# A change to a kernel

A Trainium2 kernel in raw Bass. Each change is traced through the code before it is run; then its result is given, and at the end why.

## The inputs

The reference program's inputs, by name, type and shape:

~~~text
x: float32 [64, 128, 256]
ctx_1024: float32 [64, 128, 256]
L0_xattn_igate_w: float32 [8, 768]
L0_xattn_igate_b: float32 [8]
L0_xattn_fgate_w: float32 [8, 768]
L0_xattn_fgate_b: float32 [8]
L0_xattn_ln_scale: float32 [256]
L0_ffn_w1: float32 [1024, 256]
L0_ffn_conv_w: float32 [1024, 1, 3]
L0_ffn_conv_b: float32 [1024]
L0_ffn_w2: float32 [256, 1024]
~~~

## The kernel

This version passes the check below. Parts that the changes do not touch are left out, as marked.

~~~python
from contextlib import ExitStack
import concourse.bass as bass
from concourse import mybir
ALU = mybir.AluOpType
ACT = mybir.ActivationFunctionType
AX = mybir.AxisListType
F32 = mybir.dt.float32
BF16 = mybir.dt.bfloat16
F16 = mybir.dt.float16
P = 128
HEADS = 8
SEQS = 4
MAGIC = 1.5 * 2.0 ** 23
MASKED = -1e30
LN_EPS = 1e-5
# ... lines 16 to 22 stand in the diff
    def inc(self, instruction):
        instruction.then_inc(self.sem, 1)
        self.n += 1
    def value(self):
        return self.base + self.n
    def enter(self, base):
        self.base, self.n = base, 0
# ... lines 30 to 32 left out
def build_program(nc, x, ctx_in, igate_w, igate_b, fgate_w, fgate_b, ln_scale, w1, conv_w, conv_b, w2, out):
    B, S, D = x.shape
    DH = D // HEADS
    HID = w1.shape[0]
    KC = D // P
    HC = HID // P
    GROUPS = B // SEQS
    ROWS = HEADS * SEQS
    GATES = 2 * HEADS
    TOK = SEQS * S
    PARTS = 3
    PH = PARTS * HEADS
    assert S == P and DH == 32 and TOK == 512 and HC == 8 and ROWS == 32
    with ExitStack() as stack:
        def sb(name, shape, dt):
            return stack.enter_context(nc.sbuf_tensor(name, shape, dt))
        def sem(name):
            return stack.enter_context(nc.semaphore(name))
        ident_f = sb("ident_f", [P, P], F32)
        ident_b = sb("ident_b", [P, P], BF16)
        ident_h = sb("ident_h", [P, P], F16)
# ... lines 54 to 61 stand in the diff
        w1t = sb("w1t", [P, KC, HID], F16)
        w2t = sb("w2t", [P, HC, D], F16)
        w_abs = sb("w_abs", [P, 2, HC], F32)
        w_abs1 = sb("w_abs1", [P, 2], F32)
        w_mean = sb("w_mean", [P, 2], F32)
        w_scale = sb("w_scale", [P, 2], F32)
        conv_raw = sb("conv_raw", [P, HC, 3], F32)
# ... lines 69 to 74 stand in the diff
        ve1 = sb("ve1", [P, SEQS], F32)
# ... lines 76 to 81 stand in the diff
        zmin = sb("zmin", [ROWS, S], F32)
        softp = sb("softp", [ROWS, S], F32)
        csum = sb("csum", [ROWS, S], F32)
# ... lines 85 to 91 left out
        exp_l = sb("exp_l", [2 * PH, SEQS, S], BF16)
        exp_r = sb("exp_r", [2 * PH, SEQS, HEADS, S], BF16)
        floor_t = sb("floor_t", [P, HEADS, SEQS], F32)
        decay = sb("decay", [P, 2, 2, 4 * S], F32)
        cmat = sb("cmat", [P, 2, 2, 4, S], F32)
        rowabs = sb("rowabs", [P, HEADS], F32)
        norm = sb("norm", [P, HEADS], F32)
        rnorm = sb("rnorm", [P, HEADS], F32)
        hcell = sb("hcell", [P, SEQS, D], F32)
        st2 = sb("st2", [P, SEQS, 6], F32)
# ... lines 102 to 108 stand in the diff
        mv3 = sb("mv3", [P, SEQS, 2], F32)
        ve3 = sb("ve3", [P, SEQS], F32)
        rs3 = sb("rs3", [P, SEQS], F32)
        xn3 = sb("xn3", [P, SEQS, D], F32)
# ... lines 113 to 117 left out
        xt = sb("xt", [P, 2 * KC, TOK], F16)
        hid = sb("hid", [P, HC, TOK], F32)
        absm = sb("absm", [P, 2, TOK], F32)
        mx4 = sb("mx4", [P, SEQS], F32)
        deq4 = sb("deq4", [P, SEQS], F32)
        q4 = sb("q4", [P, SEQS], F32)
        out4 = sb("out4", [P, SEQS], F32)
        q4_rows = sb("q4_rows", [P, TOK], F32)
# ... lines 126 to 133 stand in the diff
        consts = sem("consts")
        w_sum = sem("w_sum")
        w_tot = sem("w_tot")
        w_q = sem("w_q")
        w_tr = sem("w_tr")
# ... lines 139 to 144 stand in the diff
        qk_psum = sem("qk_psum")
        qk_ready = sem("qk_ready")
# ... lines 147 to 153 left out
        split_in = sem("split_in")
# ... lines 155 to 158 left out
        decayed = sem("decayed")
        scores = sem("scores")
        cmat_ready = sem("cmat_ready")
        cell_psum = sem("cell_psum")
        cell_ready = sem("cell_ready")
        stats2 = sem("stats2")
        rstd2 = sem("rstd2")
        mid_ready = sem("mid_ready")
        mid_kept = sem("mid_kept")
# ... lines 168 to 173 left out
        xt_psum = sem("xt_psum")
        xt_ready = sem("xt_ready")
        hid_psum = sem("hid_psum")
        mid_tap = sem("mid_tap")
        conv_done = sem("conv_done")
# ... lines 179 to 183 left out
        scale_rows = sem("scale_rows")
        scaled4 = sem("scaled4")
        rounded = sem("rounded")
# ... lines 187 to 189 left out
        dve_step = Count(sem("dve_step"))
        act_step = Count(sem("act_step"))
        pool_step = Count(sem("pool_step"))
# ... lines 193 to 196 left out
        def _(sp):
            def hold(s, value):
                wait_apart(sp, s, value, passed)
            sp.dma_start(gate_raw[0:HEADS, :], igate_w).then_inc(const_in, 16)
            sp.dma_start(gate_raw[HEADS:GATES, :], fgate_w).then_inc(const_in, 16)
            with nc.allow_non_contiguous_dma(reason="biases and taps, once"):
                for j, b in enumerate((igate_b, fgate_b)):
                    sp.dma_start(gate_bias[:, j:j + 1],
                                 bass.AP(b.tensor, 0, [[1, HEADS], [0, SEQS], [1, 1]])).then_inc(const_in, 16)
                sp.dma_start(conv_raw[:], conv_w.rearrange("(c p) a k -> p c (a k)", p=P)).then_inc(const_in, 16)
                sp.dma_start(conv_bias[:], conv_b.rearrange("(c p) -> p c", p=P)).then_inc(const_in, 16)
            sp.dma_start(ln_row[:], bass.AP(ln_scale.tensor, 0, [[0, P], [1, D]])).then_inc(const_in, 16)
            sp.dma_start(w_raw[:, 0, :].rearrange("p (c d) -> p c d", c=HC),
# ... lines 210 to 223 stand in the diff
                    hold(split_in, 16 * (1 + HEADS) * g)
                for kind in range(2):
                    sp.dma_start(parts_dram[kind].rearrange("a h b s -> (h b) a s"),
                                 split[kind * ROWS:(kind + 1) * ROWS]).then_inc(split_out, 16)
                hold(split_out, 32 * g + 32)
# ... lines 229 to 248 stand in the diff
            def setup():
                pe.wait_ge(consts, 1)
# ... lines 251 to 258 left out
                for w in range(2):
                    for c in range(HC * KC // 4):
# ... lines 261 to 263 left out
                        for q in range(4):
                            k = 4 * c + q
                            mm = pe.transpose(dst[:, q * P:(q + 1) * P], w_tern[:, w, k * P:(k + 1) * P], ident_h[:])
                        mm.then_inc(w_tr, 1)
# ... lines 268 to 285 stand in the diff
                    pe.wait_ge(decayed, 2 * SEQS * g)
                for c in range(2 * KC):
                    mm = pe.matmul(b_dec[:, i * GATES:(i + 1) * GATES], qk[:, i, c, :], gate_wt[:, c, :],
# ... lines 289 to 291 left out
            def turn_gates(g):
                pe.wait_ge(gates_ready, g + 1)
                for kind in range(2):
                    mm = pe.transpose(b_aux[0:ROWS, kind * S:(kind + 1) * S], gates[:, kind].rearrange("p h b -> p (h b)"),
                                      ident_f[:])
                mm.then_inc(gates_t, 1)
# ... lines 298 to 342 stand in the diff
                        k = a * KC + c
                        mm = pe.transpose(dst[:, k * S:(k + 1) * S], halves[:, i, a, c * P:(c + 1) * P], ident_h[:])
                mm.then_inc(xt_psum, 1)
# ... lines 346 to 367 stand in the diff
                    pe.wait_ge(rounded, HC * g + HC)
                    if nxt is not None:
                        pe.wait_ge(floor_done, nxt + 1)
                if i:
                    pe.wait_ge(result, SEQS * g + i)
                for c in range(HC):
# ... lines 374 to 438 stand in the diff
                act.wait_ge(act_step.sem, act_step.value())
                act.activation(softp[:], softp[:], ACT.Ln, bias=1.0).then_inc(softp_ready, 1)
            def floor_of(g):
                act.wait_ge(split_ready, g + 1)
                act.activation(floor_exp[:], floor_log[:], ACT.Exp).then_inc(floor_ready, 1)
            def keep(g, i):
                act.wait_ge(mid_ready, SEQS * g + i + 1)
                act.activation(x_mid[:, bass.ds(g * SEQS + i, 1), :].rearrange("p a d -> p (a d)"), mid[:, i, :],
                               ACT.Copy).then_inc(mid_kept, 1)
            def decays(g, i):
                for k in range(2):
# ... lines 450 to 456 stand in the diff
                act.wait_ge(deq_ready, SEQS * g + i + 1)
                act.activation(halves[:, i, 0, :], xn3[:, i, :], ACT.Copy).then_inc(high_ready, 1)
            def copy_xt(g, i):
                act.wait_ge(xt_psum, SEQS * g + i + 1)
                act.activation(xt[:, :, i * S:(i + 1) * S],
                               b_tr[:].bitcast(F16)[:, 0:2 * D].rearrange("p (c s) -> p c s", c=2 * KC),
# ... lines 463 to 526 stand in the diff
                for t in (ident_f, ident_b, ident_h):
                    pool.affine_select(out=t[:], in_=t[:], compare_op=ALU.not_equal, fill=1.0, base=0,
                                       pattern=[[-1, P]], channel_multiplier=1)
                pool.affine_select(out=mask[:], in_=mask[:], compare_op=ALU.is_ge, fill=MASKED, base=0,
# ... lines 531 to 539 stand in the diff
                return pool.tensor_tensor(rs[:, lo:lo + n], ve[:, lo:lo + n], half_neg[:, 0:n], ALU.pow)
            def rstd_x(g):
                wait_apart(pool, stats1, g + 1, passed)
                rstd(mv1, ve1, rs1, 0, SEQS).then_inc(rstd1, 1)
            def rstd_cell(g, p):
                wait_apart(pool, stats2, 2 * g + p + 1, passed)
                rstd(mv2, ve2, rs2, 2 * p, 2).then_inc(rstd2, 1)
            def norm_mid(g, p):
                wait_apart(pool, stats3, 2 * g + p + 1, passed)
                step(rstd(mv3, ve3, rs3, 2 * p, 2))
                for i in (2 * p, 2 * p + 1):
                    last = pool.tensor_scalar(xn3[:, i, :], mid[:, i, :], mv3[:, i, 0:1], rs3[:, i:i + 1], ALU.subtract, ALU.mult)
                last.then_inc(normed3, 1)
            def quantise_mid(g, p):
                wait_apart(pool, scale3, 2 * g + p + 1, passed)
                for i in (2 * p, 2 * p + 1):
                    step(pool.tensor_scalar(xn3[:, i, :], xn3[:, i, :], q3[:, i:i + 1], MAGIC, ALU.mult, ALU.add))
                    pool.tensor_scalar(xn3[:, i, :], xn3[:, i, :], -MAGIC, deq3[:, i:i + 1],
                                       ALU.add, ALU.mult).then_inc(deq_ready, 1)
            def scale_hidden(g, c):
# ... lines 560 to 593 stand in the diff
                dve_step.inc(ins)
                dve.wait_ge(dve_step.sem, dve_step.value())
# ... lines 596 to 633 left out
            def norm_x(g):
                dve.wait_ge(rstd1, g + 1)
                for i in range(SEQS):
                    dve.tensor_scalar(xn1[:, i, :], x_in[:, i, :], mv1[:, i, 0:1], rs1[:, i:i + 1],
                                      ALU.subtract, ALU.mult).then_inc(normed1, 1)
            def copy_gates(g):
                dve.wait_ge(gates_psum, g + 1)
                dve.tensor_copy(gates[:].rearrange("p k h b -> p (k h) b"),
                                b_dec[:, 0:SEQS * GATES].rearrange("p (b k) -> p k b", b=SEQS)).then_inc(gates_ready, 1)
# ... lines 643 to 664 left out
            def floor_rows(g):
                dve.wait_ge(floor_tp, g + 1)
                dve.tensor_scalar(floor_t[:].rearrange("p h b -> p (h b)"), b_aux[:, 0:ROWS], CELL_EPS, None,
                                  ALU.add).then_inc(floor_done, 1)
                dve.wait_ge(floor_done, g + 1)
            def weigh(g, i):
                for k in range(2):
                    dve.wait_ge(scores, 2 * SEQS * g + 2 * i + k + 1)
# ... lines 673 to 684 stand in the diff
                o = b_out[:].rearrange("p (h e) -> p h e", h=HEADS)
                step(dve.tensor_reduce(rowabs[:], o[:, :, DH:DH + 1], AX.X, ALU.max, apply_absolute_value=True))
# ... lines 687 to 695 left out
                if i % 2:
                    ins.then_inc(stats2, 1)
            def row(g, i):
                return x_mid[:, bass.ds(g * SEQS + i, 1), :].rearrange("p a d -> p (a d)")
# ... lines 700 to 711 stand in the diff
                dve_step.inc(ins)
                wait_apart(dve, dve_step.sem, dve_step.value(), passed)
                for i in (2 * p, 2 * p + 1):
                    ins = dve.bn_aggr(mv3[:, i, :], st3[:, i, :])
                ins.then_inc(stats3, 1)
            def max_mid(g, p):
# ... lines 718 to 721 left out
                step(dve.reciprocal(inv3[:, lo:hi], deq3[:, lo:hi]))
                dve.tensor_scalar(q3[:, lo:hi], inv3[:, lo:hi], XSCALE, None, ALU.mult).then_inc(scale3, 1)
# ... lines 724 to 735 stand in the diff
                dve.wait_ge(silu_done, HC * g + 4 * half + 4)
                ins = dve.tensor_reduce(absm[:, half, :], hid[:, 4 * half:4 * half + 4, :].rearrange("p c n -> p n c"),
                                        AX.X, ALU.max, apply_absolute_value=True)
                if half:
                    step(ins)
# ... lines 741 to 747 stand in the diff
            def round_hidden(g, c):
                dve.wait_ge(scaled4, HC * g + c + 1)
                dve.tensor_scalar(hq[:, c, :], hid[:, c, :], MAGIC, MAGIC, ALU.add, ALU.subtract).then_inc(rounded, 1)
            def finish(g, i):
                if i == 0:
                    dve.wait_ge(mid_kept, SEQS * (g + 1))
# ... lines 754 to 827 stand in the diff
    import concourse.bacc as bacc
    from concourse.bass_utils import run_bass_kernel_spmd
# ... lines 830 to 833 left out
    arrays, args = {}, []
    for name, a in given:
        a = np.ascontiguousarray(a)
        arrays[f"in_{name}"] = a
        args.append(nc.dram_tensor(f"in_{name}", a.shape, mybir.dt.from_np(a.dtype), kind="ExternalInput").ap())
# ... lines 839 to 842 left out
~~~

## The check

Each version is built for the chip and then run in the instruction-level simulator with its race detector on. The run must end, and the outputs must be finite and agree with the reference within bounds. A version can fail by a data race, a semaphore race, a deadlock, NaN or inf, wrong values, a read of memory that it has not written, or a refusal by the build. The simulator fills memory that was never written with NaN and refuses most reads of bytes that still belong to an earlier tile.

## Change 1, to the kernel above

~~~diff
--- before.py
+++ after.py
@@ -16,7 +16,6 @@
 CELL_EPS = 1e-6
 TINY = 1e-5
 XSCALE = 1024.0
-SLOT_HEAD = [0, 4, 1, 5, 2, 6, 3, 7]
 class Count:
     def __init__(self, sem):
         self.sem, self.base, self.n = sem, 0, 0
@@ -54,8 +53,6 @@
         ones_f = sb("ones_f", [P, P], F32)
         mask = sb("mask", [P, 4, P], BF16)
         half_neg = sb("half_neg", [P, SEQS], F32)
-        gate_raw = sb("gate_raw", [GATES, 3 * D], F32)
-        gate_qc = sb("gate_qc", [GATES, 2 * D], F32)
         gate_wt = sb("gate_wt", [P, 2 * KC, GATES], F32)
         gate_bias = sb("gate_bias", [ROWS, 2], F32)
         ln_row = sb("ln_row", [P, D], F32)
@@ -69,6 +66,8 @@
         tap = sb("tap", [P, HC, 3], F32)
         conv_bias = sb("conv_bias", [P, HC], F32)
         x_in = sb("x_in", [P, SEQS, D], F32)
+        ctx_rows = sb("ctx_rows", [P, SEQS, D], F32)
+        x_res = sb("x_res", [P, SEQS, D], F32)
         vals = sb("vals", [P, SEQS * D + DH], F32)
         st1 = sb("st1", [P, SEQS, 6], F32)
         mv1 = sb("mv1", [P, SEQS, 2], F32)
@@ -76,6 +75,7 @@
         rs1 = sb("rs1", [P, SEQS], F32)
         xn1 = sb("xn1", [P, SEQS, D], F32)
         qk = sb("qk", [P, SEQS, 2 * KC, S], F32)
+        q_heads = sb("q_heads", [P, SEQS, KC, 4, S], F32)
         gates = sb("gates", [P, 2, HEADS, SEQS], F32)
         zf = sb("zf", [ROWS, S], F32)
         zneg = sb("zneg", [ROWS, S], F32)
@@ -102,7 +102,6 @@
         mv2 = sb("mv2", [P, SEQS, 2], F32)
         ve2 = sb("ve2", [P, SEQS], F32)
         rs2 = sb("rs2", [P, SEQS], F32)
-        scaled = sb("scaled", [P, SEQS, D], F32)
         mid = sb("mid", [P, SEQS, D], F32)
         x_mid = sb("x_mid", [P, B, D], F32)
         st3 = sb("st3", [P, SEQS, 6], F32)
@@ -126,8 +125,11 @@
         hq = sb("hq", [P, HC, TOK], F16)
         w_raw = hid[:].rearrange("p (w c) n -> p w (c n)", w=2)
         w_tern = hq[:].rearrange("p (w c) n -> p w (c n)", w=2)
+        gate_raw = xn3[0:GATES].rearrange("p b d -> p (b d)")[:, 0:3 * D]
+        gate_qc = mid[0:GATES].rearrange("p b d -> p (b d)")[:, 0:2 * D]
         bank = [stack.enter_context(nc.psum_tensor(f"bank{i}", [P, 512], F32)) for i in range(4, 8)]
-        ring = stack.enter_context(nc.psum_tensor("ring", [P, 4, 512], F32))
+        b_hid = stack.enter_context(nc.psum_tensor("hidden", [P, 2, 512], F32))
+        b_score = stack.enter_context(nc.psum_tensor("score", [P, 2, 512], F32))
         b_dec, b_aux, b_out, b_tr = bank
         parts_dram = nc.dram_tensor("gate_parts", [2, PARTS, HEADS, SEQS, S], BF16, kind="Internal").ap()
         const_in = sem("const_in")
@@ -139,6 +141,7 @@
         w_ev = sem("w_ev")
         x_landed = sem("x_landed")
         ctx_landed = sem("ctx_landed")
+        kept = sem("kept")
         stats1 = sem("stats1")
         rstd1 = sem("rstd1")
         normed1 = sem("normed1")
@@ -210,14 +213,22 @@
                          w1.rearrange("(c p) d -> p c d", p=P)).then_inc(const_in, 16)
             sp.dma_start(w_raw[:, 1, :].rearrange("p (c d) -> p c d", c=KC),
                          w2.rearrange("(c p) d -> p c d", p=P)).then_inc(const_in, 16)
+            def keep(g):
+                if type(g) is not int or g > 0:
+                    hold(mid_ready, SEQS * g)
+                hold(x_landed, 16 * g + 16)
+                sp.dma_start(x_res[:], x_in[:]).then_inc(kept, 16)
+                if type(g) is not int or g > 0:
+                    hold(cell_psum, SEQS * g)
+                hold(ctx_landed, 16 * g + 16)
+                sp.dma_start(vals[:, 0:SEQS * D], ctx_rows[:].rearrange("p b d -> p (b d)")).then_inc(kept, 16)
             def load(g):
                 if type(g) is not int or g > 0:
-                    hold(mid_ready, SEQS * g)
+                    hold(kept, 32 * g)
+                    hold(normed1, SEQS * g)
+                    hold(qk_psum, SEQS * g)
                 sp.dma_start(x_in[:], x[bass.ds(g * SEQS, SEQS)].rearrange("b s d -> s b d")).then_inc(x_landed, 16)
-                if type(g) is not int or g > 0:
-                    hold(cell_psum, SEQS * g)
-                sp.dma_start(vals[:, 0:SEQS * D].rearrange("p (b d) -> p b d", b=SEQS),
-                             ctx_in[bass.ds(g * SEQS, SEQS)].rearrange("b s d -> s b d")).then_inc(ctx_landed, 16)
+                sp.dma_start(ctx_rows[:], ctx_in[bass.ds(g * SEQS, SEQS)].rearrange("b s d -> s b d")).then_inc(ctx_landed, 16)
             def relayout(g):
                 hold(split_ready, g + 1)
                 if type(g) is not int or g > 0:
@@ -229,20 +240,31 @@
                 if type(g) is not int or g > 0:
                     hold(exponent, 2 * SEQS * g)
                 sp.dma_start(exp_l[0:PH], parts_dram[0].rearrange("a h b s -> (a h) b s")).then_inc(split_in, 16)
-                for j, h in enumerate(SLOT_HEAD):
-                    sp.dma_start(exp_r[PH + h:2 * PH:HEADS, :, j, :], parts_dram[1][:, h]).then_inc(split_in, 16)
+                for h in range(HEADS):
+                    sp.dma_start(exp_r[PH + h:2 * PH:HEADS, :, h, :], parts_dram[1][:, h]).then_inc(split_in, 16)
             def store(g):
                 hold(result, SEQS * g + SEQS)
                 sp.dma_start(out[bass.ds(g * SEQS, SEQS)].rearrange("b s d -> s b d"),
                              x_mid[:, bass.ds(g * SEQS, SEQS), :]).then_inc(stored, 16)
+            def body(last, f, a2, a1):
+                if a2 is not None:
+                    keep(a2)
+                if a1 is not None:
+                    load(a1)
+                if last is not None:
+                    store(last)
+                if a1 is not None:
+                    relayout(a1)
             load(0)
             sp.wait_ge(consts, 1)
             relayout(0)
-            with sp.Fori(0, GROUPS - 1) as g:
-                load(g + 1)
-                relayout(g + 1)
-                store(g)
-            store(GROUPS - 1)
+            body(None, None, 0, 1)
+            body(None, 0, 1, 2)
+            with sp.Fori(1, GROUPS - 2) as g:
+                body(g - 1, g, g + 1, g + 2)
+            body(GROUPS - 3, GROUPS - 2, GROUPS - 1, None)
+            body(GROUPS - 2, GROUPS - 1, None, None)
+            body(GROUPS - 1, None, None, None)
             sp.wait_ge(stored, 16 * GROUPS)
         @block.tensor
         def _(pe):
@@ -268,18 +290,21 @@
                         n += 1
                 pe.wait_ge(w_ev, 9)
             def turn_qk(g, i):
-                if i:
-                    pe.wait_ge(qk_ready, SEQS * g + i)
-                elif type(g) is not int or g > 0:
-                    pe.wait_ge(xt_ready, SEQS * g)
+                free_b_tr(g, i)
                 pe.wait_ge(normed1, SEQS * g + i + 1)
                 for c in range(KC):
                     pe.transpose(b_tr[:, c * S:(c + 1) * S], xn1[:, i, c * P:(c + 1) * P], ident_f[:])
                 pe.wait_ge(ctx_landed, 16 * g + 16)
                 for c in range(KC):
-                    mm = pe.transpose(b_tr[:, (KC + c) * S:(KC + c + 1) * S],
-                                      vals[:, i * D + c * P:i * D + (c + 1) * P], ident_f[:])
+                    mm = pe.transpose(b_tr[:, (KC + c) * S:(KC + c + 1) * S], ctx_rows[:, i, c * P:(c + 1) * P],
+                                      ident_f[:])
                 mm.then_inc(qk_psum, 1)
+            def free_b_tr(g, i):
+                if type(g) is not int or g > (0 if i == 3 else 1):
+                    if i in (0, 3):
+                        pe.wait_ge(xt_ready, SEQS * (g - 1) + (2 if i else 0))
+                if i:
+                    pe.wait_ge(qk_ready, SEQS * g + i)
             def gate(g, i):
                 pe.wait_ge(qk_ready, SEQS * g + i + 1)
                 if i == 0 and (type(g) is not int or g > 0):
@@ -298,45 +323,43 @@
             def turn_floor(g):
                 wait_apart(pe, floor_ready, g + 1, passed)
                 pe.transpose(b_aux[:, 0:ROWS], floor_exp[:], ident_f[0:ROWS, 0:ROWS]).then_inc(floor_tp, 1)
-            def exponents(g, i):
+            def weights(g, i):
                 if i == 0:
                     pe.wait_ge(split_in, 16 * (1 + HEADS) * g + 16 * (1 + HEADS))
-                for k in range(2):
-                    pe.wait_ge(decayed, 2 * SEQS * g + 2 * i + k)
+                for c in range(KC):
+                    if type(g) is not int or g + i + c > 0:
+                        pe.wait_ge(decayed, 2 * SEQS * g + 2 * i + c)
                     pe.matmul(b_dec[:], ident_b[:], mask[:].rearrange("p j s -> p (j s)"), start=True, stop=False)
-                    pe.matmul(b_dec[:], exp_l[:, i, :],
-                              exp_r[:, i, 4 * k:4 * k + 4, :].rearrange("p j s -> p (j s)"),
+                    pe.matmul(b_dec[:], exp_l[:, i, :], exp_r[:, i, 4 * c:4 * c + 4, :].rearrange("p j s -> p (j s)"),
                               start=False, stop=True).then_inc(exponent, 1)
-                    if k == 0:
-                        score_half(g, i, 0)
-                score_half(g, i, 1)
-            def score_half(g, i, k):
-                if i:
-                    pe.wait_ge(cmat_ready, 2 * SEQS * g + 2 * i + k - 1)
-                else:
-                    pe.wait_ge(cmat_ready, 2 * SEQS * g)
-                for r in (2 * k, 2 * k + 1):
-                    for c in range(KC):
-                        mm = pe.matmul(ring[:, r, c * S:(c + 1) * S], qk[DH * r:DH * (r + 1), i, KC + c, :],
-                                       qk[DH * r:DH * (r + 1), i, c, :], start=True, stop=True)
-                mm.then_inc(scores, 1)
+                    if i:
+                        pe.wait_ge(cmat_ready, 2 * SEQS * g + 2 * i + c - 1)
+                    elif type(g) is not int or g > 0:
+                        pe.wait_ge(cmat_ready, 2 * SEQS * g)
+                    pe.matmul(b_score[:, c, :], qk[:, i, KC + c, :], q_heads[:, i, c].rearrange("p r s -> p (r s)"),
+                              start=True, stop=True).then_inc(scores, 1)
             def values(g, i):
-                pe.wait_ge(cell_ready, SEQS * g + i)
+                if i == 0:
+                    pe.wait_ge(kept, 32 * g + 32)
+                if type(g) is not int or g + i > 0:
+                    pe.wait_ge(cell_ready, SEQS * g + i)
                 v = vals[:]
-                for j, h in enumerate(SLOT_HEAD):
-                    if j % 4 == 0:
-                        pe.wait_ge(cmat_ready, 2 * SEQS * g + 2 * i + j // 4 + 1)
+                for h in range(HEADS):
+                    if h % 4 == 0:
+                        pe.wait_ge(cmat_ready, 2 * SEQS * g + 2 * i + h // 4 + 1)
                     at = i * D + h * DH
                     value_and_ones = bass.AP(v.tensor, v.offset + at, [list(v.ap[0]), [SEQS * D - at, 2], [1, DH]])
-                    mm = pe.matmul(b_out[:, 2 * DH * h:2 * DH * (h + 1)], cmat[:, i % 2, j // 4, j % 4, :],
+                    mm = pe.matmul(b_out[:, 2 * DH * h:2 * DH * (h + 1)], cmat[:, i % 2, h // 4, h % 4, :],
                                    value_and_ones, start=True, stop=True)
                 mm.then_inc(cell_psum, 1)
-            def turn_ffn_in(g, i):
+            def turn_ffn_in(g, i, nxt):
                 pe.wait_ge(low_ready, SEQS * g + i + 1)
-                if i:
+                if i in (1, 3):
                     pe.wait_ge(xt_ready, SEQS * g + i)
+                elif nxt is not None:
+                    pe.wait_ge(qk_ready, SEQS * nxt + (3 if i == 0 else 4))
                 else:
-                    pe.wait_ge(qk_ready, SEQS * g + SEQS)
+                    pe.wait_ge(xt_ready, SEQS * g + i)
                 dst = b_tr[:].bitcast(F16)
                 for a in range(2):
                     for c in range(KC):
@@ -346,22 +369,23 @@
             def hidden(g, c):
                 if c == 0:
                     pe.wait_ge(xt_ready, SEQS * g + SEQS)
-                    pe.wait_ge(cmat_ready, 2 * SEQS * g + 2 * SEQS)
-                if c >= 4:
-                    pe.wait_ge(conv_done, HC * g + c - 3)
+                    if type(g) is not int or g > 0:
+                        pe.wait_ge(scale_rows, g)
+                if c >= 2:
+                    pe.wait_ge(conv_done, HC * g + c - 1)
                 for k in range(2 * KC):
-                    mm = pe.matmul(ring[:, c % 4, :], w1t[:, k % KC, c * P:(c + 1) * P], xt[:, k, :],
+                    mm = pe.matmul(b_hid[:, c % 2, :], w1t[:, k % KC, c * P:(c + 1) * P], xt[:, k, :],
                                    start=k == 0, stop=k == 2 * KC - 1)
                 mm.then_inc(hid_psum, 1)
             def turn_max(g):
                 pe.wait_ge(absmax, g + 1)
                 for i in range(SEQS):
-                    mm = pe.transpose(ring[:, 0, i * P:(i + 1) * P], absm[:, 0, i * S:(i + 1) * S], ident_f[:])
+                    mm = pe.transpose(b_hid[:, 0, i * P:(i + 1) * P], absm[:, 0, i * S:(i + 1) * S], ident_f[:])
                 mm.then_inc(max_t, 1)
             def spread_scale(g):
                 pe.wait_ge(scale4, g + 1)
                 for i in range(SEQS):
-                    mm = pe.transpose(ring[:, 1, i * S:(i + 1) * S], q4[:, i:i + 1].broadcast_to([P, P]), ident_f[:])
+                    mm = pe.transpose(b_hid[:, 1, i * S:(i + 1) * S], q4[:, i:i + 1].broadcast_to([P, P]), ident_f[:])
                 mm.then_inc(scale_psum, 1)
             def ffn_out(g, i, nxt):
                 if i == 0:
@@ -374,65 +398,83 @@
                     mm = pe.matmul(b_aux[:, 0:D], hq[:, c, i * S:(i + 1) * S], w2t[:, c, :],
                                    start=c == 0, stop=c == HC - 1)
                 mm.then_inc(ffn_psum, 1)
-            def first_half(g, nxt):
-                for c in range(HC):
-                    hidden(g, c)
-                    if nxt is not None and c >= 2:
-                        if c % 2 == 0:
-                            turn_qk(nxt, (c - 2) // 2)
-                        else:
-                            gate(nxt, (c - 3) // 2)
-                if nxt is not None:
-                    turn_qk(nxt, 3)
-                    gate(nxt, 3)
-                    turn_gates(nxt)
-                turn_max(g)
-                spread_scale(g)
-                if nxt is not None:
-                    turn_floor(nxt)
-            def second_half(g, nxt):
-                if nxt is not None:
-                    pe.wait_ge(scale_rows, g + 1)
-                    exponents(nxt, 0)
-                    exponents(nxt, 1)
-                    values(nxt, 0)
-                    exponents(nxt, 2)
-                    values(nxt, 1)
-                    exponents(nxt, 3)
-                    values(nxt, 2)
-                    values(nxt, 3)
-                    ffn_out(g, 0, nxt)
-                    turn_ffn_in(nxt, 0)
-                    ffn_out(g, 1, nxt)
-                    turn_ffn_in(nxt, 1)
-                    ffn_out(g, 2, nxt)
-                    ffn_out(g, 3, nxt)
-                    turn_ffn_in(nxt, 2)
-                    turn_ffn_in(nxt, 3)
-                else:
-                    for i in range(SEQS):
-                        ffn_out(g, i, nxt)
+            def body(last, f, a2, a1):
+                def ffn(c):
+                    if f is not None:
+                        hidden(f, c)
+                def end(i):
+                    if last is not None:
+                        ffn_out(last, i, a2)
+                def pre(i):
+                    if a1 is not None:
+                        turn_qk(a1, i)
+                def gates_of(i):
+                    if a1 is not None:
+                        gate(a1, i)
+                def cell(w, v):
+                    if a2 is not None:
+                        if w is not None:
+                            weights(a2, w)
+                        if v is not None:
+                            values(a2, v)
+                def feed(i):
+                    if a2 is not None:
+                        turn_ffn_in(a2, i, a1)
+                ffn(0)
+                ffn(1)
+                cell(0, None)
+                ffn(2)
+                cell(1, 0)
+                ffn(3)
+                end(0)
+                cell(2, 1)
+                ffn(4)
+                end(1)
+                pre(0)
+                cell(3, 2)
+                ffn(5)
+                end(2)
+                gates_of(0)
+                pre(1)
+                cell(None, 3)
+                ffn(6)
+                end(3)
+                gates_of(1)
+                pre(2)
+                feed(0)
+                ffn(7)
+                gates_of(2)
+                feed(1)
+                pre(3)
+                gates_of(3)
+                if a1 is not None:
+                    turn_gates(a1)
+                feed(2)
+                if f is not None:
+                    turn_max(f)
+                    spread_scale(f)
+                feed(3)
+                if a1 is not None:
+                    turn_floor(a1)
             setup()
-            for i in range(SEQS):
-                turn_qk(0, i)
-                gate(0, i)
-            turn_gates(0)
-            turn_floor(0)
-            for i in range(SEQS):
-                exponents(0, i)
-                values(0, i)
-            for i in range(SEQS):
-                turn_ffn_in(0, i)
-            with pe.Fori(0, GROUPS - 1) as g:
-                first_half(g, g + 1)
-                second_half(g, g + 1)
-            first_half(GROUPS - 1, None)
-            second_half(GROUPS - 1, None)
+            body(None, None, None, 0)
+            body(None, None, 0, 1)
+            body(None, 0, 1, 2)
+            with pe.Fori(1, GROUPS - 2) as g:
+                body(g - 1, g, g + 1, g + 2)
+            body(GROUPS - 3, GROUPS - 2, GROUPS - 1, None)
+            body(GROUPS - 2, GROUPS - 1, None, None)
+            body(GROUPS - 1, None, None, None)
         @block.scalar
         def _(act):
             def copy_qk(g, i):
                 act.wait_ge(qk_psum, SEQS * g + i + 1)
-                act.activation(qk[:, i].rearrange("p c s -> p (c s)"), b_tr[:], ACT.Copy).then_inc(qk_ready, 1)
+                act.activation(qk[:, i].rearrange("p c s -> p (c s)"), b_tr[:], ACT.Copy)
+                for r in range(4):
+                    rows = slice(DH * r, DH * (r + 1))
+                    ins = act.activation(q_heads[rows, i, :, r, :], b_tr[rows, 0:KC * S].rearrange("p (c s) -> p c s", c=KC),
+                                         ACT.Copy)
+                ins.then_inc(qk_ready, 1)
             def log_sigmoid(g):
                 act.wait_ge(z_ready, g + 1)
                 act_step.inc(act.activation(softp[:], zneg[:], ACT.Exp))
@@ -450,7 +492,7 @@
                     act.wait_ge(exponent, 2 * SEQS * g + 2 * i + k + 1)
                     if i >= 2:
                         act.wait_ge(cmat_ready, 2 * SEQS * g + 2 * (i - 2) + k + 1)
-                    else:
+                    elif type(g) is not int or g > 0:
                         act.wait_ge(cmat_ready, 2 * SEQS * g)
                     act.activation(decay[:, i % 2, k, :], b_dec[:], ACT.Exp).then_inc(decayed, 1)
             def high(g, i):
@@ -463,64 +505,83 @@
                                ACT.Copy).then_inc(xt_ready, 1)
             def middle_tap(g, c):
                 act.wait_ge(hid_psum, HC * g + c + 1)
-                act.activation(hid[:, c, :], ring[:, c % 4, :], ACT.Identity, bias=conv_bias[:, c:c + 1],
+                if type(g) is not int or g > 0:
+                    act.wait_ge(rounded, HC * (g - 1) + c + 1)
+                act.activation(hid[:, c, :], b_hid[:, c % 2, :], ACT.Identity, bias=conv_bias[:, c:c + 1],
                                scale=tap[:, c, 1:2]).then_inc(mid_tap, 1)
             def silu(g, c):
                 act.wait_ge(conv_done, HC * g + c + 1)
                 act.activation(hid[:, c, :], hid[:, c, :], ACT.Silu).then_inc(silu_done, 1)
             def copy_scale(g):
                 act.wait_ge(scale_psum, g + 1)
-                act.activation(q4_rows[:], ring[:, 1, :], ACT.Copy).then_inc(scale_rows, 1)
-            def first_half(g, nxt):
-                for c in range(HC):
-                    middle_tap(g, c)
-                    if c:
-                        silu(g, c - 1)
-                    if nxt is not None and c >= 2 and c % 2 == 0:
-                        copy_qk(nxt, (c - 2) // 2)
-                silu(g, HC - 1)
-                if nxt is not None:
-                    copy_qk(nxt, 3)
+                act.activation(q4_rows[:], b_hid[:, 1, :], ACT.Copy).then_inc(scale_rows, 1)
+            def body(last, f, a2, a1):
+                def tap_of(*chunks):
+                    if f is not None:
+                        for c in chunks:
+                            middle_tap(f, c)
+                def silus(*chunks):
+                    if f is not None:
+                        for c in chunks:
+                            silu(f, c)
+                def when(group, do, i):
+                    if group is not None:
+                        do(group, i)
+                tap_of(0, 1)
+                when(a2, decays, 0)
+                tap_of(2)
+                when(a2, decays, 1)
+                tap_of(3)
+                when(a2, decays, 2)
+                tap_of(4)
+                when(a2, decays, 3)
+                when(a1, copy_qk, 0)
+                tap_of(5)
+                when(a2, keep, 0)
+                when(a2, keep, 1)
+                silus(0, 1)
+                when(a1, copy_qk, 1)
+                silus(2, 3)
+                tap_of(6)
+                when(a2, high, 0)
+                when(a2, high, 1)
+                when(a1, copy_qk, 2)
+                when(a2, copy_xt, 0)
+                tap_of(7)
+                when(a2, copy_xt, 1)
+                silus(4, 5)
+                when(a1, copy_qk, 3)
+                when(a2, keep, 2)
+                when(a2, keep, 3)
+                silus(6, 7)
+                when(a2, high, 2)
+                when(a2, high, 3)
+                if a1 is not None:
                     act.preload_act_table_set("natural_log_exp_and_others")
-                    log_sigmoid(nxt)
-                copy_scale(g)
-                if nxt is not None:
-                    floor_of(nxt)
-            def second_half(g, nxt):
-                for i in range(SEQS):
-                    decays(nxt, i)
-                for i in range(2):
-                    keep(nxt, i)
-                for i in range(2):
-                    high(nxt, i)
-                for i in range(2):
-                    copy_xt(nxt, i)
-                for i in range(2, SEQS):
-                    keep(nxt, i)
-                for i in range(2, SEQS):
-                    high(nxt, i)
-                for i in range(2, SEQS):
-                    copy_xt(nxt, i)
+                    log_sigmoid(a1)
+                when(a2, copy_xt, 2)
+                if f is not None:
+                    copy_scale(f)
+                when(a2, copy_xt, 3)
+                if a1 is not None:
+                    floor_of(a1)
             act.preload_act_table_set("natural_log_exp_and_others")
-            for i in range(SEQS):
-                copy_qk(0, i)
-            log_sigmoid(0)
-            floor_of(0)
-            second_half(None, 0)
-            with act.Fori(0, GROUPS - 1) as g:
-                act_step.enter(g + 1)
-                first_half(g, g + 1)
-                second_half(g, g + 1)
+            body(None, None, None, 0)
+            body(None, None, 0, 1)
+            body(None, 0, 1, 2)
+            with act.Fori(1, GROUPS - 2) as g:
+                act_step.enter(g + 2)
+                body(g - 1, g, g + 1, g + 2)
                 assert act_step.n == 1
-            act_step.enter(GROUPS)
-            first_half(GROUPS - 1, None)
+            body(GROUPS - 3, GROUPS - 2, GROUPS - 1, None)
+            body(GROUPS - 2, GROUPS - 1, None, None)
         @block.gpsimd
         def _(pool):
             def step(ins):
                 pool_step.inc(ins)
                 wait_apart(pool, pool_step.sem, pool_step.value(), passed)
             def setup():
-                for t, v in ((ident_f, 0.0), (ident_b, 0.0), (ident_h, 0.0), (mask, 0.0), (exp_r, 0.0),
+                for t, v in ((ident_f, 0.0), (ident_b, 0.0), (ident_h, 0.0), (mask, 0.0), (exp_r, 0.0), (q_heads, 0.0),
                              (exp_l, 1.0), (ones_f, 1.0), (half_neg, -0.5)):
                     last = pool.memset(t[:], v)
                 step(pool.memset(vals[:, SEQS * D:], 1.0))
@@ -531,9 +592,9 @@
                                    pattern=[[0, 4], [1, P]], channel_multiplier=-1)
                 for i in range(SEQS):
                     for a in range(PARTS):
-                        v = exp_r[:, i].rearrange("p (r c) s -> p r c s", c=2)
+                        v = exp_r[:, i]
                         step(pool.affine_select(out=v, in_=v, compare_op=ALU.not_equal, fill=1.0, base=-HEADS * a,
-                                                pattern=[[-1, 4], [-4, 2], [0, S]], channel_multiplier=1))
+                                                pattern=[[-1, HEADS], [0, S]], channel_multiplier=1))
                 pool.nop().then_inc(consts, 1)
             def rstd(mv, ve, rs, lo, n):
                 step(pool.tensor_scalar(ve[:, lo:lo + n], mv[:, lo:lo + n, 1], LN_EPS, 1.0, ALU.add, ALU.mult))
@@ -560,34 +621,36 @@
                 if c == 0:
                     pool.wait_ge(scale_rows, g + 1)
                 pool.tensor_tensor(hid[:, c, :], hid[:, c, :], q4_rows[:], ALU.mult).then_inc(scaled4, 1)
-            def second_half(g, nxt):
-                tail = (lambda c: scale_hidden(g, c)) if g is not None else (lambda c: None)
-                for c in range(5):
-                    tail(c)
-                if nxt is not None:
-                    rstd_cell(nxt, 0)
-                tail(5)
-                tail(6)
-                if nxt is not None:
-                    norm_mid(nxt, 0)
-                tail(7)
-                if nxt is not None:
-                    quantise_mid(nxt, 0)
-                    rstd_cell(nxt, 1)
-                    norm_mid(nxt, 1)
-                    quantise_mid(nxt, 1)
+            def body(last, f, a2, a1):
+                def products(*chunks):
+                    if last is not None:
+                        for c in chunks:
+                            scale_hidden(last, c)
+                products(0, 1, 2, 3)
+                if a1 is not None:
+                    rstd_x(a1)
+                products(4, 5, 6, 7)
+                if a2 is not None:
+                    rstd_cell(a2, 0)
+                    norm_mid(a2, 0)
+                    quantise_mid(a2, 0)
+                    rstd_cell(a2, 1)
+                    norm_mid(a2, 1)
+                    quantise_mid(a2, 1)
             setup()
-            rstd_x(0)
-            second_half(None, 0)
+            body(None, None, None, 0)
+            body(None, None, 0, 1)
+            body(None, 0, 1, 2)
             per_group = 11
             start = pool_step.value()
-            with pool.Fori(0, GROUPS - 1) as g:
-                pool_step.enter(g * per_group + start)
-                rstd_x(g + 1)
-                second_half(g, g + 1)
+            with pool.Fori(1, GROUPS - 2) as g:
+                pool_step.enter((g - 1) * per_group + start)
+                body(g - 1, g, g + 1, g + 2)
                 assert pool_step.n == per_group, pool_step.n
-            pool_step.enter(start + (GROUPS - 1) * per_group)
-            second_half(GROUPS - 1, None)
+            pool_step.enter(start + (GROUPS - 3) * per_group)
+            body(GROUPS - 3, GROUPS - 2, GROUPS - 1, None)
+            body(GROUPS - 2, GROUPS - 1, None, None)
+            body(GROUPS - 1, None, None, None)
         @block.vector
         def _(dve):
             def step(ins):
@@ -673,12 +736,11 @@
                     dve.wait_ge(decayed, 2 * SEQS * g + 2 * i + k + 1)
                     if i >= 2:
                         dve.wait_ge(cell_psum, SEQS * g + i - 1)
-                    else:
+                    elif type(g) is not int or g > 0:
                         dve.wait_ge(cell_psum, SEQS * g)
                     dve.scalar_tensor_tensor(
-                        out=cmat[:, i % 2, k].rearrange("p (r c) s -> p r (c s)", r=2),
-                        in0=ring[:, 2 * k:2 * k + 2, 0:2 * S], scalar=DH ** -0.5,
-                        in1=decay[:, i % 2, k, :].rearrange("p (r c) -> p r c", r=2),
+                        out=cmat[:, i % 2, k].rearrange("p r s -> p (r s)"), in0=b_score[:, k, :],
+                        scalar=DH ** -0.5, in1=decay[:, i % 2, k, :],
                         op0=ALU.mult, op1=ALU.mult).then_inc(cmat_ready, 1)
             def cell_norm(g, i):
                 dve.wait_ge(cell_psum, SEQS * g + i + 1)
@@ -700,12 +762,14 @@
             def residual(g, p):
                 dve.wait_ge(rstd2, 2 * g + p + 1)
                 for i in (2 * p, 2 * p + 1):
-                    step(dve.scalar_tensor_tensor(out=scaled[:, i, :], in0=hcell[:, i, :], scalar=mv2[:, i, 0:1],
+                    step(dve.scalar_tensor_tensor(out=hcell[:, i, :], in0=hcell[:, i, :], scalar=mv2[:, i, 0:1],
                                                   in1=ln_row[:], op0=ALU.subtract, op1=ALU.mult))
                     if i == 0:
-                        dve.wait_ge(mid_kept, SEQS * g)
-                    dve.scalar_tensor_tensor(out=mid[:, i, :], in0=scaled[:, i, :], scalar=rs2[:, i:i + 1],
-                                             in1=x_in[:, i, :], op0=ALU.mult, op1=ALU.add).then_inc(mid_ready, 1)
+                        dve.wait_ge(kept, 32 * g + 32)
+                        if type(g) is not int or g > 0:
+                            dve.wait_ge(mid_kept, SEQS * g)
+                    dve.scalar_tensor_tensor(out=mid[:, i, :], in0=hcell[:, i, :], scalar=rs2[:, i:i + 1],
+                                             in1=x_res[:, i, :], op0=ALU.mult, op1=ALU.add).then_inc(mid_ready, 1)
                 dve.wait_ge(mid_ready, SEQS * g + 2 * p + 2)
                 for i in (2 * p, 2 * p + 1):
                     ins = dve.bn_stats(st3[:, i, :], mid[:, i, :])
@@ -724,12 +788,16 @@
             def low(g, i):
                 dve.wait_ge(high_ready, SEQS * g + i + 1)
                 dve.tensor_tensor(halves[:, i, 1, :], xn3[:, i, :], halves[:, i, 0, :], ALU.subtract).then_inc(low_ready, 1)
-            def outer_taps(g, c):
-                h = ring[:, c % 4, :].rearrange("p (b s) -> p b s", b=SEQS)
+            def left_tap(g, c):
+                h = b_hid[:, c % 2, :].rearrange("p (b s) -> p b s", b=SEQS)
                 t = hid[:, c, :].rearrange("p (b s) -> p b s", b=SEQS)
                 dve.wait_ge(mid_tap, HC * g + c + 1)
-                step(dve.scalar_tensor_tensor(out=t[:, :, 1:], in0=h[:, :, :S - 1], scalar=tap[:, c, 0:1],
-                                              in1=t[:, :, 1:], op0=ALU.mult, op1=ALU.add))
+                dve_step.inc(dve.scalar_tensor_tensor(out=t[:, :, 1:], in0=h[:, :, :S - 1], scalar=tap[:, c, 0:1],
+                                                      in1=t[:, :, 1:], op0=ALU.mult, op1=ALU.add))
+            def right_tap(g, c):
+                h = b_hid[:, c % 2, :].rearrange("p (b s) -> p b s", b=SEQS)
+                t = hid[:, c, :].rearrange("p (b s) -> p b s", b=SEQS)
+                dve.wait_ge(dve_step.sem, dve_step.value())
                 dve.scalar_tensor_tensor(out=t[:, :, :S - 1], in0=h[:, :, 1:], scalar=tap[:, c, 2:3],
                                          in1=t[:, :, :S - 1], op0=ALU.mult, op1=ALU.add).then_inc(conv_done, 1)
             def chunk_max(g, half):
@@ -741,7 +809,7 @@
                     dve.tensor_tensor(absm[:, 0, :], absm[:, 0, :], absm[:, 1, :], ALU.max).then_inc(absmax, 1)
             def token_scale(g):
                 dve.wait_ge(max_t, g + 1)
-                step(dve.tensor_reduce(mx4[:], ring[:, 0, :].rearrange("p (b j) -> p b j", b=SEQS), AX.X, ALU.max))
+                step(dve.tensor_reduce(mx4[:], b_hid[:, 0, :].rearrange("p (b j) -> p b j", b=SEQS), AX.X, ALU.max))
                 step(dve.tensor_scalar(deq4[:], mx4[:], TINY, 1.0 / 127.0, ALU.max, ALU.mult))
                 dve.reciprocal(q4[:], deq4[:]).then_inc(scale4, 1)
                 dve_step.inc(dve.tensor_scalar(out4[:], deq4[:], w_mean[:, 1:2], None, ALU.mult))
@@ -754,74 +822,72 @@
                 dve.wait_ge(ffn_psum, SEQS * g + i + 1)
                 dve.scalar_tensor_tensor(out=row(g, i), in0=b_aux[:, 0:D], scalar=out4[:, i:i + 1], in1=row(g, i),
                                          op0=ALU.mult, op1=ALU.add).then_inc(result, 1)
-            def first_half(g, nxt):
-                for c in range(HC):
-                    outer_taps(g, c)
-                    if nxt is not None and c == 0:
-                        stats_x(nxt)
-                    if nxt is not None and c == 1:
-                        norm_x(nxt)
-                    if c == 5:
-                        chunk_max(g, 0)
-                if nxt is not None:
-                    copy_gates(nxt)
-                    gate_z(nxt)
-                chunk_max(g, 1)
-                if nxt is not None:
-                    gate_scans(nxt)
-                token_scale(g)
-                if nxt is not None:
-                    floor_rows(nxt)
-            def second_half(g, nxt):
-                rounds = (lambda *cs: [round_hidden(g, c) for c in cs]) if g is not None else (lambda *cs: None)
-                ends = (lambda i: finish(g, i)) if g is not None else (lambda i: None)
-                weigh(nxt, 0)
-                rounds(0, 1)
-                weigh(nxt, 1)
-                cell_norm(nxt, 0)
-                rounds(2, 3)
-                weigh(nxt, 2)
-                cell_norm(nxt, 1)
-                rounds(4)
-                weigh(nxt, 3)
-                residual(nxt, 0)
-                cell_norm(nxt, 2)
-                rounds(5, 6)
-                cell_norm(nxt, 3)
-                max_mid(nxt, 0)
-                rounds(7)
-                residual(nxt, 1)
-                ends(0)
-                low(nxt, 0)
-                low(nxt, 1)
-                ends(1)
-                max_mid(nxt, 1)
-                ends(2)
-                ends(3)
-                low(nxt, 2)
-                low(nxt, 3)
+            def body(last, f, a2, a1):
+                def conv(*chunks):
+                    if f is not None:
+                        for c in chunks:
+                            left_tap(f, c)
+                        for c in chunks:
+                            right_tap(f, c)
+                def when(group, do, *args):
+                    if group is not None:
+                        do(group, *args)
+                for c in range(4):
+                    when(last, round_hidden, c)
+                conv(0, 1)
+                when(a1, stats_x)
+                when(a2, weigh, 0)
+                for c in range(4, 6):
+                    when(last, round_hidden, c)
+                conv(2)
+                when(a1, norm_x)
+                when(a2, weigh, 1)
+                for c in range(6, HC):
+                    when(last, round_hidden, c)
+                when(a2, cell_norm, 0)
+                conv(3)
+                when(a2, weigh, 2)
+                when(a2, cell_norm, 1)
+                when(last, finish, 0)
+                conv(4)
+                when(a2, residual, 0)
+                when(a2, weigh, 3)
+                when(a2, cell_norm, 2)
+                when(last, finish, 1)
+                conv(5)
+                when(a2, max_mid, 0)
+                when(last, finish, 2)
+                when(a2, cell_norm, 3)
+                when(f, chunk_max, 0)
+                when(a2, residual, 1)
+                conv(6)
+                when(last, finish, 3)
+                when(a2, low, 0)
+                when(a2, low, 1)
+                conv(7)
+                when(a2, max_mid, 1)
+                when(a1, copy_gates)
+                when(a1, gate_z)
+                when(a2, low, 2)
+                when(f, chunk_max, 1)
+                when(a1, gate_scans)
+                when(a2, low, 3)
+                when(f, token_scale)
+                when(a1, floor_rows)
             setup()
-            stats_x(0)
-            norm_x(0)
-            copy_gates(0)
-            gate_z(0)
-            gate_scans(0)
-            floor_rows(0)
-            second_half(None, 0)
+            body(None, None, None, 0)
+            body(None, None, 0, 1)
+            body(None, 0, 1, 2)
             per_group = 50
             start = dve_step.value()
-            with dve.Fori(0, GROUPS - 1) as g:
-                dve_step.enter(g * per_group + start)
-                first_half(g, g + 1)
-                second_half(g, g + 1)
+            with dve.Fori(1, GROUPS - 2) as g:
+                dve_step.enter((g - 1) * per_group + start)
+                body(g - 1, g, g + 1, g + 2)
                 assert dve_step.n == per_group, dve_step.n
-            dve_step.enter(start + (GROUPS - 1) * per_group)
-            last = GROUPS - 1
-            first_half(last, None)
-            for c in range(HC):
-                round_hidden(last, c)
-            for i in range(SEQS):
-                finish(last, i)
+            dve_step.enter(start + (GROUPS - 3) * per_group)
+            body(GROUPS - 3, GROUPS - 2, GROUPS - 1, None)
+            body(GROUPS - 2, GROUPS - 1, None, None)
+            body(GROUPS - 1, None, None, None)
 def kernel(x, ctx_1024, L0_xattn_igate_w, L0_xattn_igate_b, L0_xattn_fgate_w, L0_xattn_fgate_b,
            L0_xattn_ln_scale, L0_ffn_w1, L0_ffn_conv_w, L0_ffn_conv_b, L0_ffn_w2):
     import numpy as np
~~~

### Trace

1. Hunks in order.
- `SLOT_HEAD` goes; heads take natural order.
- `gate_raw` and `gate_qc` become views of `xn3` and `mid`; `scaled` goes; `ctx_rows`, `x_res` and `q_heads` are new.
- `ring` (4 banks) splits into `b_hid` (2) and `b_score` (2).
- New semaphore `kept`; SP gains `keep`, and `load` gets new holds.
- PE: `turn_qk` with `free_b_tr`, `weights`, `values`, `turn_ffn_in` with `nxt`, `hidden` over 2 banks, and a four-stage `body(last, f, a2, a1)`.
- ACT: `copy_qk` also fills `q_heads`; `middle_tap` waits on `rounded`; new `body`.
- Pool: `q_heads` memset, new `affine_select` pattern, new `body`.
- DVE: `weigh` from `b_score`, `hcell` in place, `x_res`, split taps, new `body`.

2. PSUM and space. Four single banks plus 2 plus 2 give 8 banks. With D = 256, SBUF loses 3072 + 2048 + 4096 bytes and gains 4096 + 4096 + 16384, a net of +15360 per partition. Some buffer lines are left out, so no total can be formed.

3. Head order. The `affine_select` value is p - 8a - h, so row 8a + h gets 1 in slot h. The DMAs fill `exp_r[PH + h:2 * PH:HEADS, :, h, :]`. Score bank c, block r is head 4c + r, because `q_heads[rows, i, :, r, :]` holds only rows 32r to 32r+31 and zeros elsewhere. `values` reads `cmat[:, i % 2, h // 4, h % 4, :]`. All three orders agree.

4. Who writes `q_heads` first? The Pool memset comes before `pool.nop().then_inc(consts, 1)`, with stepped Pool instructions between. PE waits for `consts`, and ACT writes only after `qk_psum`. The zeros come first. The partial writes start at partitions 0, 32, 64 and 96, with matching [32, 2, 128] shapes.

5. Is `x_in` or `vals` overwritten early? `load(1)` holds `kept` 32, `normed1` 4 and `qk_psum` 4. `keep(1)` holds `mid_ready` 4 before `x_res` and `cell_psum` 4 before `vals`. `values(g, 0)` and `residual` wait for `kept` 32g + 32, the full count of both DMAs. `load(g + 1)` holds that same value before the next `keep` adds to it. The Trainium skill's page "DMA: Bandwidth & Descriptors" warns about shared DMA semaphores with partial counts; here each wait needs both complete. `xn1` is covered as well: `stats_x` works on loaded `x_in`, and that load waited for the earlier transposes.

6. `b_tr` users on PE per body: pre 0, pre 1, pre 2, feed 0, feed 1, pre 3, feed 2, feed 3. For a1 = 3, a2 = 2: pre 0 waits `xt_ready` 8 (feed 3 of group 1); feed 0 waits `qk_ready` 15; feed 1 waits `xt_ready` 9; pre 3 waits `xt_ready` 10 and `qk_ready` 15; feed 2 waits `qk_ready` 16; feed 3 waits `xt_ready` 11. Every predecessor is named. With `nxt` None, feeds 0 and 2 wait for `xt_ready` 4g and 4g + 2, also correct.

7. `qk[:, i]` is overwritten by `copy_qk(a1, i)` while group a2 still needs scores from it. `turn_qk(a1, 0)` follows `weights(a2, 2)`, and pre 1 follows `weights(a2, 3)`. The page "TensorE: Matmul & The Clock Gate" has matmuls completing in program order, so `qk_psum` covers those reads.

8. `b_dec` and `b_score`. `gate(a1, 0)` waits for `decayed` 8·a1; `turn_gates` waits for `gates_ready` before the next body's `weights`. Score bank c waits for `cmat_ready` 8g + 2i + c - 1, exactly the product of (i-1, c).

9. `b_hid` and `hid`. `hidden(g, c)` waits for `conv_done` 8g + c - 1, the chunk two back. Chunk 0 waits for `scale_rows` g. `middle_tap(g, c)` waits for `rounded` 8(g-1) + c + 1, so the old contents of `hid[:, c]` have been used.

10. Does `xt` survive until the last hidden chunk? It is one buffer, `xt = sb("xt", [P, 2 * KC, TOK], F16)`, with no group index. `hidden(f, c)` reads `xt[:, k, :]`, all 512 tokens, for every c. PE's order is `ffn(6)`, `end(3)`, `gates_of(1)`, `pre(2)`, `feed(0)`, `ffn(7)`, `gates_of(2)`, `feed(1)`. The transposes of `feed(0)` for group a2 increment `xt_psum` before the matmuls of `hidden(f, 7)`.
ACT's order is `tap_of(6)`, two `high`, `copy_qk` 2, `copy_xt` 0, then `tap_of(7)`.

11. Take `body(None, 0, 1, 2)`, so f = 0, a2 = 1. `copy_xt(1, 0)` waits for `xt_psum` 5, met by `turn_ffn_in(1, 0)`, and writes `xt[:, :, 0:128]`. `hidden(0, 7)` is next on PE. It waits only for `conv_done` 6 and reads `xt[:, k, 0:512]` in 4 matmuls of group 0's data.

12. Does another wait close that? ACT has met `hid_psum` 7 in `middle_tap(0, 6)`; chunk 7 is value 8, which ACT waits for only in `middle_tap(0, 7)`, after the write. `high` and `copy_qk(2, 2)` depend on DVE work and on PE work before `feed(0)`. The `xt_ready` wait in `hidden` sits under `c == 0` and guards the other direction. Nothing orders the read and the write. The old schedule put all `turn_ffn_in` of the next group after all hidden chunks; the removed layout carried that order.

13. `copy_xt(1, 1)` comes after `tap_of(7)` and is safe, as are 2 and 3. The conflict is the first 128 token columns, in every body where both f and a2 exist, the loop's bodies included.

14. Would a hang come first? ACT `tap_of(5)` precedes `keep`, DVE `residual(a2, 0)` precedes `conv(5)`, and `finish` 0, 1, 2 precede what `end` 1, 2, 3 need. `low` 3 precedes `token_scale`, and `copy_xt` 2 precedes `copy_scale`. No cycle appears. Pool steps are 1 + 2 + 4 + 4 = 11, as asserted; ACT has 1. DVE's 50 rests partly on left-out lines.

15. Ranking: the one fault found is the unordered pair on `xt`, ACT's `copy_xt(a2, 0)` against PE's `hidden(f, 7)`. It is present whatever the timing and can also spoil values, but the race detector should meet it first, in the third body. The forecast is a data race.

Verdict before the run: it fails with a data race (chance of passing: 4 in 100).

### Result

The version failed with a data race.

~~~text
RaceCondition: Single-core race (core 0)
WRITE(xt) without proper synchronization with prior op READ(xt) which is PE instruction #288, but this WRITE is only synchronized with PE instructions through #287.
Prior Instruction I-681 :  PE Matmult wait:S[conv_done]>=6 out=[dt.float32@hidden_set+512:[[1024, 128], [1, 512]]] in=[dt.float16@xt_set:[[2048, 128], [1, 512]], dt.float16@w1t_set+896:[[2048, 128], [1, 128]]] start_tensor_calc=True stop_tensor_calc=False tile_size=(128, 128) tile_position=(0, 0) 
Current Instruction I-1588 : ACT Activation wait:S[xt_psum]>=5 out=[dt.float16@xt_set:[[2048, 128], [512, 4], [1, 128]]] in=[dt.float16@bank7_set:[[1024, 128], [1, 512]], 0, 1, 0] func=ActivationFunctionType.Copy  update:S[xt_ready]++1
~~~

## Trying a fix

Steps 10 to 12 found this fault: the write of xt is I-1588, copy_xt(1, 0), after xt_psum 5. The read is I-681, the c = 7 matmul of hidden(0, 7), after conv_done 6; it is PE #288, while the write is synchronized only through #287.

~~~diff
--- before.py
+++ after.py
@@ -547,6 +547,6 @@
                 when(a2, high, 1)
                 when(a1, copy_qk, 2)
+                tap_of(7)
                 when(a2, copy_xt, 0)
-                tap_of(7)
                 when(a2, copy_xt, 1)
                 silus(4, 5)
~~~

Now middle_tap(f, 7) waits for hid_psum 8f + 8 before any copy_xt of a2, so all hidden reads come first. PE issues ffn(7) after feed(0) and before feed(1), and it needs only conv_done 8f + 6, so no cycle appears. Counts and space stay the same. A hidden second race in the loop or tail bodies, or in left-out lines, remains the main risk; the other buffers traced show none. Chance of passing: 86 in 100.

The patched version passed the check.

The pass confirms that the reordered ACT lines close the race and that the run ends, with no second fault showing; the patched version was not run on a chip. The patch cures the fault: `copy_xt(a2, 0)` now follows the wait on `hid_psum` for chunk 7. That copy can no longer overlap `hidden(f, 7)`, and `feed(1)`, which waits for the copy, now also depends on that tap. The four-stage layout stays.

## Why change 1 failed

The deciding rule is in the code and the message: a wait covers PE work only up to the instruction that raised the count, so `xt_psum` says nothing of a chunk issued after `feed(0)`. In the first kernel the next group's `turn_ffn_in` followed all of `hidden` on PE, so `xt_psum` itself covered the reads.

The Trainium skill's architecture page calls unsynchronized access by independent engines a real hazard. A chip could mix group 1's tokens into group 0's chunk 7; not run.

The trace in hindsight. The forecast was right. Steps 10 to 12 decided it, and the message bears them out.

The recount holds for the `b_tr` waits 8, 15, 9, 10, 16 and 11, for the net 15360 bytes and for the 11 Pool steps. Steps 2 and 14 stayed open on left-out lines, for the space total and DVE's 50. That the patched version passes settles both, since it changes neither: it builds and ends. It also bears out step 14's finding of no cycle, with the one ACT pair in its new order.

To carry over. When a software pipeline interleaves two groups over a single buffer, check for each overwrite that it is ordered after the last read of the old group, by its own wait, by an earlier wait on its engine or through a chain of waits. A wait for the new data is enough only where its producer comes after that last read, on the same engine or through a chain of waits. In the patched version `copy_xt(a2, 0)` still waits for a count of `xt_psum` raised before the last read, and the earlier wait on `hid_psum` gives the order.
